# A change to a kernel

A Trainium2 kernel in Tile for eight cores. Each change is traced through the code before it is run; then its result is given, and at the end why.

## The kernel

This version passes the check below. Parts that the changes do not touch are left out, as marked.

~~~python
from contextlib import ExitStack
import ml_dtypes
import numpy as np
import concourse.bass as bass
from concourse import mybir
F32 = mybir.dt.float32
BF16 = mybir.dt.bfloat16
ACT = mybir.ActivationFunctionType
ALU = mybir.AluOpType
AX = mybir.AxisListType
GROUPS = [list(range(8))]
OK_LO, OK_HI = 1e-30, 1e20
ALLC = ("core_a", "core_b", "hbm")
def input_shard_spec():
    s = {k: (ALLC, None) for k in ("L0_ffn_w1", "L0_ffn_w2")}
    s.update({"L1_xattn_" + k: (ALLC, None) for k in ("Wq", "Wk", "Wv", "Wo")})
    return s
def kernel(tc, ins, outs):
    nc = tc.nc
    out = outs[0]
    par = (np.arange(128) // 16) % 2
    msk = np.stack([par == 0, par == 1], 1).astype(np.float32)
# ... lines 23 to 27 left out
    with ExitStack() as es:
        es.enter_context(tc.block(schedule_with_timeline_sim=True))
        P = es.enter_context(tc.sbuf_pool(name="main", bufs=1))
        WK = es.enter_context(tc.sbuf_pool(name="work", bufs=2))
        PT = es.enter_context(tc.sbuf_pool(name="pt", bufs=3))
        ps_s = es.enter_context(tc.psum_pool(name="ps_s", bufs=2))
        ps_t = es.enter_context(tc.psum_pool(name="ps_t", bufs=2))
        ps_m = es.enter_context(tc.psum_pool(name="ps_m", bufs=2))
        def sb(shape, dt, name):
            return P.tile(shape, dt, name=name)
        GW = sb([128, 8, 770], BF16, "GW")
        SW = sb([128, 770], BF16, "SW")
        OUT = sb([128, 1026], BF16, "OUT")
        GA = sb([128, 8, 512], BF16, "GA")
        GM = sb([64, 8, 256], BF16, "GM")
        OM = sb([64, 256], BF16, "OM")
        GB = sb([128, 8, 514], BF16, "GB")
        cc = es.enter_context(tc.collective(replica_groups=GROUPS, shared_outs=[GW[:], GA[:], GM[:], GB[:]], sems=6))
# ... lines 46 to 51 left out
        def load_w(eng, key):
            t = sb([128, 2, 256], BF16, "n_" + key)
            eng.dma_start(out=t[:], in_=ins[key][:, :].rearrange("(o p) c -> p o c", p=128))
            wn[key] = t
        def regs(eng):
            pid = eng.partition_id()
            j = eng.snap(pid // 2)
            odd = eng.snap(pid % 2)
            return dict(M0=eng.snap(pid * 64), H0=eng.snap(j * 896 + odd * 64 + 896), F0=eng.snap(j * 896 + odd * 512 + 512),
                        F1=eng.snap(j * 896 + odd * 512 + 640), cj=eng.snap(j * 128), cH=eng.snap(j * 896 + 896))
        def ld3(eng, dst, src):
            return eng.dma_start(out=dst, in_=src.rearrange("(t p) d -> p t d", p=128))
# ... lines 64 to 87 left out
        V = [sb([128, 5, 16, 17], BF16, f"V{l}") for l in range(2)]
# ... lines 89 to 97 left out
        VR = {"L0_xattn_bq": 0, "L1_xattn_bq": 1}
        BC = {"L0_xattn_bk": 0, "L1_xattn_bk": 2, "L1_xattn_bv": 4, "L0_ffn_b1": 6}
        bct = {k: sb([128, 256], BF16, "bc_" + k) for k in ("L0_xattn_bv", "L0_ffn_b2", "L1_xattn_bo")}
        rwn = sb([8, 256], BF16, "rwn")
        def row(key):
            nc.gpsimd.dma_start(out=vrow[0:1, VR[key], :], in_=ins[key][:].rearrange("(a p) -> a p", a=1))
        def brw(key):
            n = 8 if key == "L0_ffn_b1" else 2
            nc.gpsimd.dma_start(out=brow[BC[key]:BC[key] + n, :], in_=ins[key][:].rearrange("(g p) -> g p", p=128))
# ... lines 107 to 114 left out
        def late_small_loads():
            for k in BC:
                brw(k)
            for k in bct:
                if k != "L1_xattn_bo":
                    nc.gpsimd.dma_start(out=bct[k][:], in_=ins[k][:].unsqueeze(0).to_broadcast([128, 256]))
        def later_small_loads():
            nc.gpsimd.dma_start(out=bct["L1_xattn_bo"][:], in_=ins["L1_xattn_bo"][:].unsqueeze(0).to_broadcast([128, 256]))
            row("L1_xattn_bq")
            nc.gpsimd.dma_start(out=vrow[0:1, 2, 0:8], in_=ins["L1_ffn_router_b"][:].rearrange("(a p) -> a p", a=1))
            nc.gpsimd.dma_start(out=rwn[:], in_=ins["L1_ffn_router_w"][:, :])
        def ev(eng, out_, in_):
            if eng is nc.scalar:
                nc.scalar.copy(out_, in_)
            else:
                eng.tensor_copy(out_, in_)
        def transp_w(src, eng, name):
            dst = sb([128, 2, 256], BF16, name)
            pt = ps_t.tile([128, 2, 256], BF16, name="pt", tag="pt")
            for o in range(2):
                for c in range(2):
                    nc.tensor.transpose(pt[:, c, o * 128:(o + 1) * 128], src[:, o, c * 128:(c + 1) * 128], ident[:])
            ev(eng, dst[:], pt[:])
            return dst
# ... lines 139 to 141 left out
        ve = sb([128, 4, 4], F32, "ve")
        xnT = [sb([128, 2, 512], BF16, f"xnT{i}") for i in range(4)]
        def ln_stats(k, X, t):
            nc.vector.bn_stats(st[:, k, t, :], X[:, t, :])
            nc.vector.bn_aggr(mv[:, k, t, :], st[:, k, t, :])
        def ln_rest(k, X, tiles, eng):
            a, b = tiles[0], tiles[-1] + 1
            nc.vector.tensor_scalar(ve[:, k, a:b], mv[:, k, a:b, 1], 1e-5, None, ALU.add)
            pw = nc.gpsimd.tensor_tensor(rs[:, k, a:b], ve[:, k, a:b], mhalf[:, a:b], ALU.pow)
            xn = WK.tile([128, 4, 256], BF16, name="xn", tag="xn")
            pt = ps_t.tile([128, 2, len(tiles) * 128], BF16, name="pt", tag="pt")
            for i, t in enumerate(tiles):
                nc.vector.tensor_scalar(xn[:, t, :], X[:, t, :], mv[:, k, t, 0:1], rs[:, k, t:t + 1], ALU.subtract, ALU.mult)
                for c in range(2):
                    nc.tensor.transpose(pt[:, c, i * 128:(i + 1) * 128], xn[:, t, c * 128:(c + 1) * 128], ident[:])
            ev(eng, xnT[k][:, :, a * 128:b * 128], pt[:])
            return pw
        wT0 = {}
        def lhs_w(l, k, c, g):
            if l == 0:
                return wT0[k][:, c, g * 128:(g + 1) * 128]
            return WQK[:, c, ("Wq", "Wk").index(k), 128 * g:128 * g + 128]
        def rhs_w(l, k, c):
            if l == 0:
                return wT0[k][:, c, :]
            m = "Wq Wk Wv Wo".split().index(k)
            o = 512 + c * 128 + m * 32
            return GW[:, :, o:o + 32]
        al1 = sb([128, 8], F32, "al1")
        WQK = sb([128, 2, 2, 256], BF16, "WQK")
        cT = sb([128, 2, 640], BF16, "cT")
        KT = [[sb([128, 2, 640], BF16, f"KT{l}_{p}") for p in range(2)] for l in range(2)]
        Q = [sb([128, 2, 512], BF16, f"Q{l}") for l in range(2)]
        bkm = sb([128, 6], F32, "bkm")
        def make_cT(slots, eng):
            n = len(slots)
            pt = ps_t.tile([128, 2, n * 128], BF16, name="pt", tag="pt")
            for i, s in enumerate(slots):
                for c in range(2):
                    nc.tensor.transpose(pt[:, c, i * 128:(i + 1) * 128], ctx[:, s, c * 128:(c + 1) * 128], ident[:])
            ev(eng, cT[:, :, slots[0] * 128:(slots[0] + n) * 128], pt[:])
        def make_k0(slots):
            n = len(slots) * 128
            a = slots[0] * 128
            for g in range(2):
                pool, nm = (ps_m, "pm") if g == 0 else (ps_t, "pt")
                pm = pool.tile([128, 512], F32, name=nm, tag=nm)
                for c in range(2):
                    nc.tensor.matmul(pm[:, 0:n], lhs_w(0, "Wk", c, g), cT[:, c, a:a + n], start=c == 0, stop=c == 1)
                for p in range(2):
                    if g == 0:
                        nc.vector.tensor_scalar(KT[0][p][:, g, a:a + n], pm[:, 0:n], bcol[:, g:g + 1], msk4[:, p:p + 1], ALU.add, ALU.mult)
                    else:
                        nc.scalar.activation(KT[0][p][:, g, a:a + n], pm[:, 0:n], ACT.Identity, bias=bkm[:, 4 * p + g:4 * p + g + 1], scale=msk4[:, p:p + 1])
        def make_q(l, tiles, eng=None):
            n = len(tiles) * 128
            a = tiles[0] * 128
            pm = ps_m.tile([128, 2, n], F32, name="pm", tag="pm")
            br = vrow[:, VR[f"L{l}_xattn_bq"], :]
            for g in range(2):
                for c in range(2):
                    nc.tensor.matmul(pm[:, g, :], lhs_w(l, "Wq", c, g), xnT[2 * l][:, c, a:a + n], start=c == 0, stop=False)
                nc.tensor.matmul(pm[:, g, :], br[:, g * 128:(g + 1) * 128], ones5[:, 0:n], start=False, stop=True)
            ev(eng or nc.vector, Q[l][:, :, a:a + n], pm[:])
        def make_k(l, slots, eng):
            n = len(slots) * 128
            a = slots[0] * 128
            for g in range(2):
                pm = ps_m.tile([128, 512], F32, name="pm", tag="pm")
                for c in range(2):
                    nc.tensor.matmul(pm[:, 0:n], lhs_w(l, "Wk", c, g), cT[:, c, a:a + n], start=c == 0, stop=c == 1)
                bc = bcol[:, 2 * l + g:2 * l + g + 1]
                nc.vector.tensor_scalar(KT[l][0][:, g, a:a + n], pm[:, 0:n], bc, msk4[:, 0:1], ALU.add, ALU.mult)
                nc.scalar.activation(KT[l][1][:, g, a:a + n], pm[:, 0:n], ACT.Identity, bias=bkm[:, 2 * l + g:2 * l + g + 1], scale=msk4[:, 1:2])
        def make_k1(slots):
            n = len(slots) * 128
            a = slots[0] * 128
            for g in range(2):
                pm = ps_m.tile([128, 512], F32, name="pm", tag="pm")
                for c in range(2):
                    nc.tensor.matmul(pm[:, 0:n], lhs_w(1, "Wk", c, g), cT[:, c, a:a + n], start=c == 0, stop=c == 1)
                nc.vector.tensor_scalar(KT[1][0][:, g, a:a + n], pm[:, 0:n], bcol[:, 2 + g:3 + g], None, ALU.add)
            for p in (1, 0):
                nc.vector.tensor_scalar(KT[1][p][:, :, a:a + n], KT[1][0][:, :, a:a + n], msk4[:, p:p + 1], None, ALU.mult)
        def make_v(l, slots, eng):
            n = len(slots)
            pm = ps_m.tile([128, 2, 256], F32, name="pm", tag="pm")
            for i, s in enumerate(slots):
                for c in range(2):
                    nc.tensor.matmul(pm[:, i, :], cT[:, c, s * 128:(s + 1) * 128], rhs_w(l, "Wv", c), start=c == 0, stop=c == 1)
            ev(eng, V[l][:, slots[0]:slots[0] + n, :, 0:16], pm[:, 0:n, :].rearrange("p s (h d) -> p s h d", h=16))
        recs = sb([128, 2, 4, 16], F32, "recs")
        rec = [recs[:, l, :, :] for l in range(2)]
        def attn_scores(l, t):
            Pt = PT.tile([128, 4, 4, 128], BF16, name="Pt", tag="Pt")
            segs = ((0, 64, 0), (64, 64, 1)) if t == 0 else ((0, 128, t + 1),)
            for half in range(2):
                S = ps_s.tile([128, 2, 4, 128], F32, name="S", tag="S")
                if l == 0:
                    for s2 in range(2):
                        nc.tensor.matmul(S[:, s2, :, :], ident[:], MT[:, t, :].unsqueeze(1).to_broadcast([128, 4, 128]),
                                         start=True, stop=False, skip_group_check=True)
                for g in range(2):
# ... lines 245 to 256 left out
        def attn_av(l, t, Pt, segs, res_out):
            OB = ps_m.tile([128, 512], F32, name="pm", tag="pm")
            O = OB[:, 0:272].rearrange("p (h d) -> p h d", d=17)
            for h in range(16):
                s, p, g = (h % 8) // 2, h % 2, h // 8
                for (q0, qn, slot) in segs:
                    nc.tensor.matmul(O[q0:q0 + qn, h, :], Pt[:, s, g * 2 + p, q0:q0 + qn], V[l][:, slot, h, :], start=True, stop=True, skip_group_check=True)
            nc.vector.reciprocal(recs[:, l, t, :], O[:, :, 16])
            nc.vector.tensor_tensor(res_out, O[:, :, 0:16], recs[:, l, t, :].unsqueeze(2).to_broadcast([128, 16, 16]), ALU.mult)
        X = sb([128, 4, 256], F32, "X")
        Xb = sb([128, 4, 256], F32, "Xb")
        xbv = sb([128, 4, 256], F32, "xbv")
        MT = sb([128, 4, 128], BF16, "MT")
# ... lines 270 to 272 left out
        def sc(l, t):
            Ps[l, t] = attn_scores(l, t)
        def av0(t):
            Pt, segs = Ps[0, t]
            tmp = WK.tile([128, 16, 16], F32, name="tmp", tag="tmp")
            attn_av(0, t, Pt, segs, tmp[:])
            nc.gpsimd.tensor_tensor(X[:, t, :], tmp[:].rearrange("p h d -> p (h d)"), xbv[:, t, :], ALU.add)
# ... lines 280 to 282 left out
        def weight_prep():
            al = sb([128, 2], F32, "al")
            ah = sb([128, 2], BF16, "ah")
            pt = ps_t.tile([128, 2, 128], BF16, name="pt", tag="pt")
# ... lines 287 to 290 left out
            nc.vector.tensor_reduce(al[:, 1:2], w2n[:], AX.X, ALU.add, apply_absolute_value=True)
            nc.vector.tensor_scalar(al[:, 0:1], al[:, 0:1], 1.0 / 256, None, ALU.mult)
            nc.vector.tensor_copy(SW[:, 768:769], al[:, 0:1])
            nc.vector.tensor_tensor(SW[:, 769:770], al[:, 0:1], SW[:, 768:769], ALU.subtract)
            nc.vector.tensor_copy(ah[:, 0:1], al[:, 1:2])
            nc.vector.tensor_tensor(ah[:, 1:2], al[:, 1:2], ah[:, 0:1], ALU.subtract)
            pa = ps_t.tile([128, 2], F32, name="pt", tag="pt")
            nc.tensor.matmul(pa[:], quad[:], ah[:], start=True, stop=True)
            nc.vector.tensor_reduce(al[:, 1:2], pa[:], AX.X, ALU.add)
            nc.scalar.activation(w2s[:], w2n[:], ACT.Sign)
            nc.vector.tensor_scalar(w2s[:], w2s[:], al[:, 1:2], 1.0 / 1024, ALU.mult, ALU.mult)
        A, B = (0, 1), (2, 3)
        wT0["Wk"] = transp_w(wn["L0_xattn_Wk"], nc.scalar, "wk0T")
# ... lines 304 to 307 left out
        warm = ps_m.tile([128, 512], F32, name="pm", tag="pm")
# ... lines 309 to 314 left out
        pb = ps_t.tile([128, 14], BF16, name="pt", tag="pt")
        nc.tensor.transpose(pb[:, 0:2], brow0[:], ident[0:2, 0:2])
        nc.vector.tensor_copy(bcol[:, 0:2], pb[:, 0:2])
        nc.vector.tensor_scalar(bkm[:, 0:2], bcol[:, 0:2], msk4[:, 0:1], None, ALU.mult)
        nc.vector.tensor_scalar(bkm[:, 4:6], bcol[:, 0:2], msk4[:, 1:2], None, ALU.mult)
        pt = ps_t.tile([128, 4, 128], BF16, name="pt", tag="pt")
        for t in range(4):
# ... lines 322 to 329 left out
        make_k0((0, 1))
        nc.vector.tensor_scalar(MT[:], pt[:], 1.0, 40000.0, ALU.subtract, ALU.mult)
        ms = tc.manual_schedule(engines={mybir.EngineType.PE, mybir.EngineType.Activation, mybir.EngineType.DVE, mybir.EngineType.Pool})
        ms.__enter__()
        def ln_a(k, a, b):
            nc.vector.tensor_scalar(ve[:, k, a:b], mv[:, k, a:b, 1], 1e-5, None, ALU.add)
            nc.gpsimd.tensor_tensor(rs[:, k, a:b], ve[:, k, a:b], mhalf[:, a:b], ALU.pow)
        def new_xn():
            return WK.tile([128, 4, 256], BF16, name="xn", tag="xn")
        def ln_x(k, t, xn):
            nc.vector.tensor_scalar(xn[:, t, :], X[:, t, :], mv[:, k, t, 0:1], rs[:, k, t:t + 1], ALU.subtract, ALU.mult)
        def ln_t(pt, i, xn, t):
            for c in range(2):
                nc.tensor.transpose(pt[:, c, i * 128:(i + 1) * 128], xn[:, t, c * 128:(c + 1) * 128], ident[:])
        def pt_tile(shape, dt):
            return ps_t.tile(shape, dt, name="pt", tag="pt")
        def pm_new(pool=ps_m):
            nm = "pm" if pool is ps_m else "pt"
            return pool.tile([128, 512], F32, name=nm, tag=nm)
        def v_mm(l, slots, pool=ps_m):
            pm = pm_new(pool)
            for i, s in enumerate(slots):
                for c in range(2):
                    nc.tensor.matmul(pm[:, i * 256:i * 256 + 256], cT[:, c, s * 128:(s + 1) * 128], rhs_w(l, "Wv", c), start=c == 0, stop=c == 1)
            return pm
        def v_ev(l, slots, pm, eng):
            n = len(slots)
            ev(eng, V[l][:, slots[0]:slots[0] + n, :, 0:16], pm[:, 0:n * 256].rearrange("p (s h d) -> p s h d", s=n, h=16))
        def k_mm(slots, g, pool=ps_t):
            n = len(slots) * 128
            a = slots[0] * 128
            pm = pm_new(pool)
            for c in range(2):
                nc.tensor.matmul(pm[:, 0:n], lhs_w(1, "Wk", c, g), cT[:, c, a:a + n], start=c == 0, stop=c == 1)
            return pm
        def k_raw(slots, g, pm, eng):
            n = len(slots) * 128
            a = slots[0] * 128
            if eng is nc.vector:
                nc.vector.tensor_scalar(KT[1][0][:, g, a:a + n], pm[:, 0:n], bcol[:, 2 + g:3 + g], None, ALU.add)
            else:
                nc.scalar.activation(KT[1][0][:, g, a:a + n], pm[:, 0:n], ACT.Identity, bias=bcol[:, 2 + g:3 + g])
        def k_mask(slots, gs):
            n = len(slots) * 128
            a = slots[0] * 128
            for p in (1, 0):
                nc.vector.tensor_scalar(KT[1][p][:, gs, a:a + n], KT[1][0][:, gs, a:a + n], msk4[:, p:p + 1], None, ALU.mult)
        def av_mm(l, t, OB=None):
            Pt, segs = Ps[l, t]
            OB = OB or pm_new()
            O = OB[:, 0:272].rearrange("p (h d) -> p h d", d=17)
            for h in range(16):
                s, p, g = (h % 8) // 2, h % 2, h // 8
                for (q0, qn, slot) in segs:
                    nc.tensor.matmul(O[q0:q0 + qn, h, :], Pt[:, s, g * 2 + p, q0:q0 + qn], V[l][:, slot, h, :], start=True, stop=True, skip_group_check=True)
            return O
        def av_ev(l, t, O, dst):
            nc.vector.reciprocal(recs[:, l, t, :], O[:, :, 16])
            nc.vector.tensor_tensor(dst, O[:, :, 0:16], recs[:, l, t, :].unsqueeze(2).to_broadcast([128, 16, 16]), ALU.mult)
        def x_add(t, O):
            tmp = WK.tile([128, 16, 16], F32, name="tmp", tag="tmp")
            av_ev(0, t, O, tmp[:])
            nc.vector.tensor_tensor(X[:, t, :], tmp[:].rearrange("p h d -> p (h d)"), xbv[:, t, :], ALU.add)
        def h_mm(tiles, b, S=None):
            n = len(tiles) * 128
            a = tiles[0] * 128
            S = S or ps_s.tile([128, 2, 256], F32, name="S", tag="S")
            for k in range(2):
                for c in range(2):
                    nc.tensor.matmul(S[:, k, 0:n], GW[:, b + k, c * 128:(c + 1) * 128], xnT[1][:, c, a:a + n], start=c == 0, stop=c == 1)
            for k in range(2):
                nc.scalar.activation(hT[:, b + k, a:a + n], S[:, k, 0:n], ACT.Gelu, bias=bcol[:, 6 + b + k:7 + b + k], scale=al1[:, b + k:b + k + 1])
        def o_mm(t, pm=None, b0=0, b1=8):
            pm = pm or pm_new()
            for b in range(b0, b1):
                nc.tensor.matmul(pm[:, 0:256], hT[:, b, t * 128:(t + 1) * 128], GW[:, :, 256 + b * 32:256 + b * 32 + 32], start=b == 0, stop=b == 7)
            return pm
        def o_ev(t, pm):
            nc.vector.tensor_tensor(X[:, t, :], Xb[:, t, :], pm[:, 0:256], ALU.add)
            ln_stats(2, X, t)
        def pre_add(tiles, bias):
            for t in tiles:
                nc.gpsimd.tensor_tensor(Xb[:, t, :], X[:, t, :], bias, ALU.add)
        def q_mm(tiles, g, pm):
            n = len(tiles) * 128
            a = tiles[0] * 128
            for c in range(2):
                nc.tensor.matmul(pm[:, g * 256:g * 256 + n], lhs_w(1, "Wq", c, g), xnT[2][:, c, a:a + n], start=c == 0, stop=False)
            nc.tensor.matmul(pm[:, g * 256:g * 256 + n], vrow[:, 1, g * 128:(g + 1) * 128], ones5[:, 0:n], start=False, stop=True)
        def s_tile(t, half, fill=0):
            S = ps_s.tile([128, 2, 4, 128], F32, name="S", tag="S")
            for i in range(fill):
                nc.tensor.matmul(S[:, i % 2, :, :], ident[:], ones5[:], start=True, stop=True, skip_group_check=True)
            return S
        def s_half(t, half, S=None):
            if half == 0:
                Pt = PT.tile([128, 4, 4, 128], BF16, name="Pt", tag="Pt")
                Ps[1, t] = (Pt, ((0, 64, 0), (64, 64, 1)) if t == 0 else ((0, 128, t + 1),))
            Pt, segs = Ps[1, t]
            S = S or s_tile(t, half)
            s_half_mm(t, half, S)
            s_half_exp(t, half, S)
        def s_half_mm(t, half, S):
            if half == 0 and (1, t) not in Ps:
                Ps[1, t] = (PT.tile([128, 4, 4, 128], BF16, name="Pt", tag="Pt"), ((0, 128, t + 1),))
            Pt, segs = Ps[1, t]
            for g in range(2):
                for (q0, qn, slot) in segs:
                    for p in range(2):
                        for s2 in range(2):
                            s = half * 2 + s2
                            nc.tensor.matmul(
                                S[:, s2, g * 2 + p, q0:q0 + qn],
                                KT[1][p][32 * s:32 * s + 32, g, slot * 128:slot * 128 + 128],
                                Q[1][32 * s:32 * s + 32, g, t * 128 + q0:t * 128 + q0 + qn],
                                start=True, stop=True, skip_group_check=True)
        def s_half_exp(t, half, S):
            nc.scalar.activation(Ps[1, t][0][:, half * 2:half * 2 + 2, :, :], S[:], ACT.Exp, scale=0.25)
        def at_t(at):
            pt = pt_tile([128, 2, 128], BF16)
            for c in range(2):
                nc.tensor.transpose(pt[:, c, :], at[:, c * 128:(c + 1) * 128], ident[:])
            return pt
        def at_ev(pt):
            aT = WK.tile([128, 2, 128], BF16, name="aT", tag="aT")
            nc.vector.tensor_copy(aT[:], pt[:])
            return aT
        def wo_mm(aT, pool=ps_m):
            pm = pm_new(pool)
            for c in range(2):
                nc.tensor.matmul(pm[:, 0:256], aT[:, c, :], rhs_w(1, "Wo", c), start=c == 0, stop=c == 1)
            return pm
        def at_new(t, O):
            at = WK.tile([128, 256], BF16, name="at", tag="at")
            av_ev(1, t, O, at[:].rearrange("p (h d) -> p h d", h=16))
            return at
        WQK_done = []
        def k0_mm(slots, g, out_):
            a = slots[0] * 128
            n = len(slots) * 128
            for c in range(2):
                nc.tensor.matmul(out_, lhs_w(0, "Wk", c, g), cT[:, c, a:a + n], start=c == 0, stop=c == 1)
        def k0_ev(slots, g, src, eng):
            a = slots[0] * 128
            n = len(slots) * 128
            for p in range(2):
                dst = KT[0][p][:, g, a:a + n]
                if eng is nc.vector:
                    nc.vector.tensor_scalar(dst, src, bcol[:, g:g + 1], msk4[:, p:p + 1], ALU.add, ALU.mult)
                else:
                    nc.scalar.activation(dst, src, ACT.Identity, bias=bkm[:, 4 * p + g:4 * p + g + 1], scale=msk4[:, p:p + 1])
        def s0_mm(t, half):
            s0_rest(t, half, s0_new(t, half))
        def s0_new(t, half):
            if half == 0:
                Ps[0, t] = (PT.tile([128, 4, 4, 128], BF16, name="Pt", tag="Pt"), ((0, 64, 0), (64, 64, 1)) if t == 0 else ((0, 128, t + 1),))
            S = ps_s.tile([128, 2, 4, 128], F32, name="S", tag="S")
            for s2 in range(2):
                nc.tensor.matmul(S[:, s2, :, :], ident[:], MT[:, t, :].unsqueeze(1).to_broadcast([128, 4, 128]),
                                 start=True, stop=False, skip_group_check=True)
            return S
        def s0_rest(t, half, S):
            for g in range(2):
                for (q0, qn, slot) in Ps[0, t][1]:
                    for p in range(2):
                        for s2 in range(2):
                            s = half * 2 + s2
                            nc.tensor.matmul(S[:, s2, g * 2 + p, q0:q0 + qn], KT[0][p][32 * s:32 * s + 32, g, slot * 128:slot * 128 + 128],
                                             Q[0][32 * s:32 * s + 32, g, t * 128 + q0:t * 128 + q0 + qn], start=False, stop=True, skip_group_check=True)
            nc.scalar.activation(Ps[0, t][0][:, half * 2:half * 2 + 2, :, :], S[:], ACT.Exp, scale=0.25)
# ... lines 500 to 502 left out
        wT0["Wv"] = wv0T
        ptv = pt_tile([128, 2, 256], BF16)
        for o in range(2):
            for c in range(2):
                nc.tensor.transpose(ptv[:, c, o * 128:(o + 1) * 128], wn["L0_xattn_Wv"][:, o, c * 128:(c + 1) * 128], ident[:])
        nc.scalar.copy(wv0T[:], ptv[:])
        xn = new_xn()
        for t in (2, 3):
            nc.vector.tensor_scalar(xn[:, t, :], xb[:, t, :], mv[:, 0, t, 0:1], rs[:, 0, t:t + 1], ALU.subtract, ALU.mult)
        S00 = [s0_new(0, 0), None]
        pk2 = pm_new()
        for g in range(2):
            k0_mm((2,), g, pk2[:, g * 128:g * 128 + 128])
        s0_rest(0, 0, S00[0])
        ptc = ps_m.tile([128, 2, 256], BF16, name="pm", tag="pm")
# ... lines 518 to 523 left out
        s0_mm(0, 1)
        pkg = [pm_new(ps_t) for _ in range(2)]
        for g in range(2):
            k0_mm((3, 4), g, pkg[g][:, 0:256])
        k0_ev((3, 4), 0, pkg[0][:, 0:256], nc.vector)
        k0_ev((3, 4), 1, pkg[1][:, 0:256], nc.scalar)
        ptb = ps_m.tile([128, 2, 256], BF16, name="pm", tag="pm")
        ln_t(ptb, 0, xn, 2)
        ln_t(ptb, 1, xn, 3)
        nc.vector.tensor_copy(xnT[0][:, :, 256:512], ptb[:])
        s0_mm(1, 0)
        ptw = ps_m.tile([128, 4, 128], BF16, name="pm", tag="pm")
# ... lines 536 to 540 left out
        for c in range(2):
            nc.vector.tensor_copy(SW[:, 256:512].rearrange("p (q c o) -> p c q o", q=4, c=2)[:, c, :, :],
                                  ptw[:, 2 + c, :].rearrange("p (o q) -> p q o", q=4))
        cc.remote_dma_broadcast_einops(GW[:], SW[:], remote_sem=cc.sems[0], repeat="R p f -> S p R f")
        gw_send = cc.last_trigger
        s0_mm(1, 1)
        pqb = pm_new()
        for g in range(2):
            for c in range(2):
                nc.tensor.matmul(pqb[:, g * 256:g * 256 + 256], lhs_w(0, "Wq", c, g), xnT[0][:, c, 256:512], start=c == 0, stop=False)
            nc.tensor.matmul(pqb[:, g * 256:g * 256 + 256], vrow[:, 0, g * 128:(g + 1) * 128], ones5[:, 0:256], start=False, stop=True)
        nc.vector.tensor_copy(Q[0][:, :, 256:512], pqb[:].rearrange("p (g n) -> p g n", g=2))
        pv01 = v_mm(0, (0, 1), ps_t)
        v_ev(0, (0, 1), pv01, nc.scalar)
        pv2 = v_mm(0, (2,))
        v_ev(0, (2,), pv2, nc.vector)
        s0_mm(2, 0)
        O0 = av_mm(0, 0, pm_new(ps_t))
        nc.vector.reciprocal(recs[:, 0, 0, :], O0[:, :, 16])
        tmps = [WK.tile([128, 16, 16], F32, name="tmp", tag="tmp") for _ in range(2)]
        def norm(t, O):
            nc.vector.tensor_tensor(tmps[t % 2][:], O[:, :, 0:16], recs[:, 0, t, :].unsqueeze(2).to_broadcast([128, 16, 16]), ALU.mult)
        def resid(t):
            nc.vector.tensor_tensor(X[:, t, :], tmps[t % 2][:].rearrange("p h d -> p (h d)"), xbv[:, t, :], ALU.add)
        O1 = av_mm(0, 1, pm_new(ps_t))
        s0_mm(2, 1)
        norm(0, O0)
        nc.vector.reciprocal(recs[:, 0, 1, :], O1[:, :, 16])
        resid(0)
        norm(1, O1)
        nc.vector.bn_stats(st[:, 1, 0, :], X[:, 0, :])
        resid(1)
# ... lines 573 to 577 left out
        s0_mm(3, 0)
        pb = pt_tile([128, 14], BF16)
        nc.tensor.transpose(pb[:], brow[:], ident[0:14, 0:14])
        nc.vector.tensor_copy(bcol[:, 2:14], pb[:, 2:14])
# ... lines 582 to 585 left out
        rwT = sb([128, 2, 8], BF16, "rwT")
        xn = new_xn()
        ln_x(1, 0, xn)
        ln_x(1, 1, xn)
        O2 = av_mm(0, 2)
        nc.vector.reciprocal(recs[:, 0, 2, :], O2[:, :, 16])
        pt = pt_tile([128, 2, 256], BF16)
        ln_t(pt, 0, xn, 0)
        ln_t(pt, 1, xn, 1)
        Sh = ps_s.tile([128, 2, 256], F32, name="S", tag="S")
        for _ in range(2):
            nc.tensor.matmul(Sh[:].rearrange("p k n -> p (k n)"), ident[:], ones5[:], start=True, stop=True, skip_group_check=True)
        O3 = av_mm(0, 3)
        nc.vector.tensor_copy(xnT[1][:, :, 0:256], pt[:])
        cc.wait_inc(cc.sems[0], 16, acquire=[GW[:]])
        E1 = [sb([128, 2, 1024], BF16, f"e1_{e}") for e in range(8)]
        E2 = [sb([128, 8, 256], BF16, f"e2_{e}") for e in range(8)]
        for e in range(8):
            for dst, key in ((E1[e], "L1_ffn_experts_inter"), (E2[e], "L1_ffn_experts_out")):
                d = nc.sync.dma_start(out=dst[:], in_=ins[key][e, :, :].rearrange("(k p) i -> p k i", p=128))
                tc.add_manual_dep(d.ins, gw_send.ins.name, mybir.DependencyInfo(mybir.DependencyClass.Sync, mybir.DependencyReason.DATA), reason="weights exchange first")
        tmps = [WK.tile([128, 16, 16], F32, name="tmp", tag="tmp") for _ in range(2)]
# ... lines 608 to 610 left out
        h_mm(A, 2)
        nc.vector.reciprocal(recs[:, 0, 3, :], O3[:, :, 16])
        resid(2)
        norm(3, O3)
        nc.vector.bn_stats(st[:, 1, 2, :], X[:, 2, :])
        resid(3)
# ... lines 617 to 629 left out
        for c in range(2):
            nc.vector.tensor_scalar(bvb[:, c, :], ones[:], bcol[:, 4 + c:5 + c], None, ALU.mult)
        pk = k_mm((0, 1, 2), 0)
        k_raw((0, 1, 2), 0, pk, nc.scalar)
        xn = new_xn()
        ln_x(1, 2, xn)
        ln_x(1, 3, xn)
        pcb = pm_new()
        for c in range(2):
            nc.tensor.matmul(pcb[:, 0:256], bvb[:, c, :], rhs_w(1, "Wo", c), start=c == 0, stop=c == 1)
        po0 = o_mm(0, None, 0, 4)
        pt = pt_tile([128, 2, 256], BF16)
        ln_t(pt, 0, xn, 2)
        ln_t(pt, 1, xn, 3)
        nc.vector.tensor_copy(xnT[1][:, :, 256:512], pt[:])
        o_mm(0, po0, 4, 8)
        h_mm(B, 0)
# ... lines 647 to 655 left out
        h_mm(B, 4)
        pv = v_mm(1, (0, 1), ps_t)
        h_mm(B, 6)
        nc.scalar.activation(tdum[:, 1:2], hT[:, 7, 511:512], ACT.Exp)
        prw = pt_tile([128, 2, 8], BF16)
        for c in range(2):
            nc.tensor.transpose(prw[:, c, :], rwn[0:8, c * 128:(c + 1) * 128], ident[0:8, 0:8])
# ... lines 663 to 671 left out
        k_raw((3, 4), 1, pkb, nc.scalar)
        xn = new_xn()
        ln_x(2, 0, xn)
        ln_x(2, 1, xn)
        k_raw((0, 1, 2), 1, pk, nc.vector)
        k_mask((0, 1, 2), slice(1, 2))
        pt = pt_tile([128, 2, 256], BF16)
        ln_t(pt, 0, xn, 0)
        ln_t(pt, 1, xn, 1)
        po2 = o_mm(2, None, 0, 5)
        nc.vector.tensor_copy(xnT[2][:, :, 0:256], pt[:])
        pq = pm_new(ps_t)
        for g in range(2):
            q_mm(A, g, pq)
        nc.scalar.copy(Q[1][:, :, 0:256], pq[:].rearrange("p (g n) -> p g n", g=2))
        o_mm(2, po2, 5, 8)
        def fill(dst, n):
            for _ in range(n):
                nc.tensor.matmul(dst, ident[:], ones5[:], start=True, stop=True, skip_group_check=True)
        def mul(t, O):
            at = WK.tile([128, 256], BF16, name="at", tag="at")
            nc.vector.tensor_tensor(at[:].rearrange("p (h d) -> p h d", h=16), O[:, :, 0:16], recs[:, 1, t, :].unsqueeze(2).to_broadcast([128, 16, 16]), ALU.mult)
            return at
        def rcp(t, O):
            nc.vector.reciprocal(recs[:, 1, t, :], O[:, :, 16])
        def out_add(t, pw):
            nc.vector.tensor_tensor(OUT[:, t * 256:t * 256 + 256], Xb[:, t, :], pw[:, 0:256], ALU.add)
        s_half(0, 0)
        s_half(0, 1)
        po3 = o_mm(3)
        nc.vector.tensor_tensor(X[:, 2, :], Xb[:, 2, :], po2[:, 0:256], ALU.add)
        nc.vector.bn_stats(st[:, 2, 2, :], X[:, 2, :])
        k_mask((3, 4), slice(0, 2))
        nc.vector.bn_aggr(mv[:, 2, 2, :], st[:, 2, 2, :])
        s_half(1, 0)
        nc.vector.tensor_tensor(X[:, 3, :], Xb[:, 3, :], po3[:, 0:256], ALU.add)
        pv2 = v_mm(1, (2,), ps_t)
        nc.vector.bn_stats(st[:, 2, 3, :], X[:, 3, :])
        O0 = av_mm(1, 0)
        nc.vector.bn_aggr(mv[:, 2, 3, :], st[:, 2, 3, :])
        ln_a(2, 2, 4)
        v_ev(1, (2,), pv2, nc.vector)
        pv = v_mm(1, (3, 4))
        rcp(0, O0)
        s_half(1, 1)
        v_ev(1, (3, 4), pv, nc.scalar)
        at0 = mul(0, O0)
        xn = new_xn()
        ln_x(2, 2, xn)
        pta = ps_s.tile([128, 2, 128], BF16, name="S", tag="S")
        for c in range(2):
            nc.tensor.transpose(pta[:, c, :], at0[:, c * 128:(c + 1) * 128], ident[:])
        pt = pt_tile([128, 2, 256], BF16)
        pq = pm_new(ps_t)
        ln_t(pt, 0, xn, 2)
        aT = at_ev(pta)
        ln_x(2, 3, xn)
        fill(pq[:], 1)
        pw0 = wo_mm(aT)
        ln_t(pt, 1, xn, 3)
        nc.scalar.copy(xnT[2][:, :, 256:512], pt[:])
        nc.vector.tensor_tensor(X[:, 0, :], Xb[:, 0, :], pw0[:, 0:256], ALU.add)
        ln_stats(3, X, 0)
        ln_a(3, 0, 1)
        fill(pq[:], 1)
        q_mm(B, 0, pq)
        q_mm(B, 1, pq)
        nc.scalar.copy(Q[1][:, :, 256:512], pq[:].rearrange("p (g n) -> p g n", g=2))
        nc.gpsimd.tensor_copy(OUT[:, 0:256], X[:, 0, :])
        pre_add(B, cb2[:])
        s20 = s_tile(2, 0, 2)
        s_half(2, 0, s20)
        O1 = av_mm(1, 1)
        s_half(2, 1)
        xn = new_xn()
        ln_x(3, 0, xn)
        rcp(1, O1)
        pt3 = pt_tile([128, 2, 128], BF16)
        plt = pm_new(ps_t)
        pl = plt[:, 0:8]
        fill(plt[:], 1)
        ln_t(pt3, 0, xn, 0)
        nc.vector.tensor_copy(xnT[3][:, :, 0:128], pt3[:])
        at1 = mul(1, O1)
        xT3 = xnT[3]
        cc.remote_dma_broadcast_einops(GA[64:128, :, 0:256], OUT[64:128, 0:256], remote_sem=cc.sems[5], repeat="R p f -> S p R f")
        cc.wait_inc(cc.sems[5], 16, acquire=[GA[64:128, :, 0:256]])
        GX = (1, 3, 5, 7)
        xg = sb([128, 2, 4, 64], BF16, "xg")
        gt = sb([128, 8, 64], BF16, "gt")
        he4 = [a[:].rearrange("p c (b t) -> p c b t", t=64) for a in (Q[0], xnT[2], xnT[0], xnT[1])]
        he = [he4[e // 2][:, e % 2, :, :] for e in range(8)]
        def e_mm(e, dst):
            for b in range(8):
                for c in range(2):
                    rhs = xg[:, c, GX.index(e), :] if e in GX else xT3[:, c, 0:64]
                    nc.tensor.matmul(dst[:, b, :], E1[e][:, c, b * 128:(b + 1) * 128], rhs, start=c == 0, stop=c == 1)
        def e_ev(e, src):
            if e in GX:
                nc.scalar.activation(he[e], src, ACT.Relu)
            else:
                nc.vector.scalar_tensor_tensor(he[e], src, 0.0, gt[:, e, :].unsqueeze(1).to_broadcast([128, 8, 64]), ALU.max, ALU.mult)
        def e_tile():
            return ps_s.tile([128, 2, 8, 64], F32, name="S", tag="S")
        nc.tensor.matmul(pl[0:64, :], ones[:, 0:64], vrow[:, 2, 0:8], start=True, stop=False)
        s30 = s_tile(3, 0)
        s_half_mm(3, 0, s30)
        for c in range(2):
            nc.tensor.matmul(pl[0:64, :], xT3[:, c, 0:64], rwT[:, c, :], start=False, stop=c == 1)
        nmx = sb([64, 1], F32, "nmx")
        nc.vector.tensor_reduce(nmx[:], pl[0:64, :], AX.X, ALU.max, negate=True)
        we = sb([64, 8], F32, "we")
        web = sb([64, 8], BF16, "web")
        wsum = sb([64, 1], F32, "wsum")
        nc.scalar.activation(we[:], pl[0:64, :], ACT.Exp, bias=nmx[:], accum_out=wsum[:])
        s_half_exp(3, 0, s30)
        e0t = pm_new()
        p0 = e0t[:].rearrange("p (b t) -> p b t", t=64)
        e_mm(0, p0)
        pt1 = at_t(at1)
        nc.vector.tensor_copy(web[:], we[:])
        aT1 = at_ev(pt1)
        s31 = s_tile(3, 1)
        s_half_mm(3, 1, s31)
        pw = pt_tile([128, 8, 64], F32)
        for e in range(8):
            nc.tensor.matmul(pw[:, e, :], web[:, e:e + 1].to_broadcast([64, 128]), ident[0:64, 0:64], start=True, stop=True)
        nc.scalar.copy(gt[:], pw[:])
        s_half_exp(3, 1, s31)
        pw1 = wo_mm(aT1, ps_t)
        out_add(1, pw1)
        cc.remote_dma_broadcast_einops(GA[:, :, 256:512], OUT[:, 256:512], remote_sem=cc.sems[1], repeat="R p f -> S p R f")
        cc.wait_inc(cc.sems[1], 16, acquire=[GA[:, :, 256:512]])
        O2 = av_mm(1, 2)
        rcp(2, O2)
        p24 = e_tile()
        e_mm(2, p24[:, 0, :, :])
        at2 = mul(2, O2)
        e_ev(0, p0)
        e_mm(4, p24[:, 1, :, :])
        pt2 = at_t(at2)
        aT2 = at_ev(pt2)
        for c in range(2):
            nc.vector.tensor_tensor(xg[:, c, :, :], gt[:, 1:8:2, :], xT3[:, c, 0:64].unsqueeze(1).to_broadcast([128, 4, 64]), ALU.mult)
        p61 = e_tile()
        e_mm(6, p61[:, 0, :, :])
        O3 = av_mm(1, 3)
        pw2 = wo_mm(aT2, ps_t)
        e_ev(2, p24[:, 0, :, :])
        e_mm(1, p61[:, 1, :, :])
        rcp(3, O3)
        out_add(2, pw2)
        cc.remote_dma_broadcast_einops(GB[:, :, 0:256], OUT[:, 512:768], remote_sem=cc.sems[2], repeat="R p f -> S p R f")
        cc.wait_inc(cc.sems[2], 16, acquire=[GB[:, :, 0:256]])
        at3 = mul(3, O3)
        e_ev(4, p24[:, 1, :, :])
        e_ev(1, p61[:, 1, :, :])
        po = ps_m.tile([128, 2, 64], F32, name="pm", tag="pm")
        def moe_o(e, first=False, last=False):
            for b in range(8):
                for d in range(2):
                    nc.tensor.matmul(po[:, d, :], E2[e][:, b, d * 128:(d + 1) * 128], he[e][:, b, :],
                                     start=first and b == 0, stop=last and b == 7, skip_group_check=True)
        moe_o(0, first=True)
        pt3 = at_t(at3)
        aT3 = at_ev(pt3)
        e_ev(6, p61[:, 0, :, :])
        moe_o(2)
        pw3 = wo_mm(aT3, ps_t)
        out_add(3, pw3)
        p35 = e_tile()
        e_mm(3, p35[:, 0, :, :])
        e_mm(5, p35[:, 1, :, :])
        wok = sb([64, 8], F32, "wok")
        nc.vector.tensor_scalar(wok[:], we[:], 1e-36, None, ALU.is_ge)
        nc.vector.tensor_reduce(OUT[0:64, 1025:1026], wok[:], AX.X, ALU.min)
        okc = sb([128, 128], F32, "okc")
        rf = recs[:].rearrange("p l t h -> p (l t h)")
        nc.gpsimd.tensor_scalar(okc[:], rf, OK_LO, OK_HI, ALU.max, ALU.min)
        nc.vector.tensor_tensor(okc[:], okc[:], rf, ALU.is_equal)
        nc.vector.tensor_reduce(OUT[:, 1024:1025], okc[:], AX.X, ALU.min)
        cc.remote_dma_broadcast_einops(GB[:, :, 256:514], OUT[:, 768:1026], remote_sem=cc.sems[4], repeat="R p f -> S p R f")
        cc.wait_inc(cc.sems[4], 16, acquire=[GB[:, :, 256:514]])
        nc.vector.reciprocal(wsum[:], wsum[:])
        moe_o(4)
        e_ev(3, p35[:, 0, :, :])
        e_ev(5, p35[:, 1, :, :])
        moe_o(1)
        p7 = ps_s.tile([128, 8, 64], F32, name="S", tag="S")
        e_mm(7, p7)
        e_ev(7, p7[:])
        for e in (6, 3, 5):
            moe_o(e)
        pf = ps_t.tile([128, 16], F32, name="pt", tag="pt")
        nc.tensor.matmul(pf[0:1, 0:16].rearrange("p (r k) -> p r k", k=2), ones[:, 0:1], GB[:, :, 512:514], start=True, stop=True)
        nok = sb([1, 1], F32, "nok")
        bad = sb([1, 1], mybir.dt.int32, "bad")
        nc.vector.tensor_reduce(nok[:], pf[0:1, 0:16], AX.X, ALU.add)
        nc.vector.tensor_scalar(bad[:], nok[:], 2047.5, None, ALU.is_lt)
        moe_o(7, last=True)
        o2 = out[:, :, :].rearrange("b s d -> (b s) d")
        oT = sb([128, 2, 64], BF16, "oT")
        nc.vector.tensor_copy(oT[:], po[:])
        pt = ps_t.tile([64, 2, 128], BF16, name="pt", tag="pt")
        for d in range(2):
            nc.tensor.transpose(pt[:, d, :], oT[:, d, :], ident[:])
        nc.vector.scalar_tensor_tensor(OM[:], pt[:].rearrange("p d c -> p (d c)"), wsum[:], X[0:64, 0, :], ALU.mult, ALU.add)
        cc.remote_dma_broadcast_einops(GM[:], OM[:], remote_sem=cc.sems[3], repeat="R p f -> S p R f")
        cc.wait_inc(cc.sems[3], 16, acquire=[GM[:]])
        ms.__exit__(None, None, None)
        ob = o2[512:4096, :].rearrange("(j b p) d -> b p j d", j=4, p=128)
        hs = o2[512:4096, :].rearrange("(j b p) d -> b p j d", j=4, p=64)[6:8]
        for odd in range(2):
            nc.sync.dma_start(out=hs[odd], in_=GA[64:128, odd:8:2, 0:256])
        for odd in range(2):
            nc.sync.dma_start(out=ob[4 * odd], in_=GA[:, odd:8:2, 256:512])
        for t in range(2):
            for odd in range(2):
                nc.sync.dma_start(out=ob[4 * odd + 1 + t], in_=GB[:, odd:8:2, t * 256:t * 256 + 256])
        nc.sync.dma_start(out=o2[0:512, :].rearrange("(r p) d -> p r d", p=64), in_=GM[:])
        flag = nc.values_load(bad[0:1, 0:1], min_val=0, max_val=1)
        def exact_batch(b, FB):
            row0 = b * 128
            def fb(shape, dt, name):
                return FB.tile(shape, dt, name="f_" + name)
            xbb, cbb, mbb = fb([128, 256], BF16, "x"), fb([128, 256], BF16, "c"), fb([128, 128], BF16, "m")
            nc.sync.dma_start(out=xbb[:], in_=x2[bass.ds(row0, 128), :])
            nc.sync.dma_start(out=cbb[:], in_=c2[bass.ds(row0, 128), :])
            nc.sync.dma_start(out=mbb[:], in_=m2[bass.ds(row0, 128), :])
            Xf = xbv[:, 0, :]
            nc.vector.tensor_copy(Xf, xbb[:])
            mf = fb([128, 128], F32, "mf")
            nc.vector.tensor_scalar(mf[:], mbb[:], 1.0, 40000.0, ALU.subtract, ALU.mult)
            fst, fmv, fve, frs = fb([128, 6], F32, "st"), fb([128, 2], F32, "mv"), fb([128, 1], F32, "ve"), fb([128, 1], F32, "rs")
            fxn, fxT, fcT = fb([128, 256], BF16, "xn"), fb([128, 2, 128], BF16, "xT"), fb([128, 2, 128], BF16, "cT")
            fQ, fK, fV = fb([128, 2, 128], BF16, "Q"), [fb([128, 2, 128], BF16, f"K{p}") for p in range(2)], fb([128, 256], BF16, "V")
            fS = X[:].rearrange("p t (a k) -> p (t a) k", k=128)
            fP, fPT = (xnT[i][:].rearrange("p c (a k) -> p (c a) k", k=128) for i in range(2))
            fmx, fat, fhT = fb([128, 8], F32, "mx"), xbv[:, 1, :], hT[:, :, 0:128]
            fatb = fb([128, 256], BF16, "atb")
            def tr2(dst, src):
                pt = ps_t.tile([128, 2, 128], BF16, name="pt", tag="pt")
                for c in range(2):
                    nc.tensor.transpose(pt[:, c, :], src[:, c * 128:(c + 1) * 128], ident[:])
                nc.vector.tensor_copy(dst[:], pt[:])
            def ln():
                nc.vector.bn_stats(fst[:], Xf)
                nc.vector.bn_aggr(fmv[:], fst[:])
                nc.gpsimd.tensor_scalar(fve[:], fmv[:, 1:2], 1e-5, None, ALU.add)
                nc.gpsimd.tensor_tensor(frs[:], fve[:], mhalf[:, 0:1], ALU.pow)
                nc.vector.tensor_scalar(fxn[:], Xf, fmv[:, 0:1], frs[:], ALU.subtract, ALU.mult)
                tr2(fxT, fxn)
            def pm_tile():
                return ps_m.tile([128, 512], F32, name="pm", tag="pm")
            def attention(l):
# ... lines 927 to 933 left out
                for g in range(2):
                    for c in range(2):
                        nc.tensor.matmul(pm[:, g * 128:g * 128 + 128], lhs_w(l, "Wk", c, g), fcT[:, c, :], start=c == 0, stop=c == 1)
                    for p in range(2):
                        nc.vector.tensor_scalar(fK[p][:, g, :], pm[:, g * 128:g * 128 + 128], bcol[:, 2 * l + g:2 * l + g + 1], msk4[:, p:p + 1], ALU.add, ALU.mult)
                pm = pm_tile()
                for c in range(2):
                    nc.tensor.matmul(pm[:, 0:256], fcT[:, c, :], rhs_w(l, "Wv", c), start=c == 0, stop=c == 1)
                nc.vector.tensor_copy(fV[:], pm[:, 0:256])
                O = pm_tile()
                for half in range(2):
                    S = ps_s.tile([128, 2, 4, 128], F32, name="S", tag="S")
# ... lines 946 to 952 left out
                    if l == 0:
                        nc.vector.tensor_tensor(fS, S8, mf[:].unsqueeze(1).to_broadcast([128, 8, 128]), ALU.add)
                    else:
                        nc.vector.tensor_copy(fS, S8)
                    nc.vector.tensor_reduce(fmx[:], fS, AX.X, ALU.max)
                    nc.vector.tensor_tensor(fS, fS, fmx[:].unsqueeze(2).to_broadcast([128, 8, 128]), ALU.subtract)
                    nc.scalar.activation(fS, fS, ACT.Exp, scale=0.25)
                    nc.vector.tensor_reduce(fmx[:], fS, AX.X, ALU.add)
                    nc.vector.reciprocal(fmx[:], fmx[:])
                    nc.vector.tensor_tensor(fP, fS, fmx[:].unsqueeze(2).to_broadcast([128, 8, 128]), ALU.mult)
                    pt = ps_t.tile([128, 8, 128], BF16, name="pt", tag="pt")
                    for i in range(8):
# ... lines 965 to 1007 left out
            nc.vector.reciprocal(fws[:], fws[:])
            nc.vector.tensor_scalar(fw[:], fw[:], fws[:], None, ALU.mult)
            nc.vector.tensor_scalar(fsel[:], fw[:], 0.0, None, ALU.is_gt)
            nc.vector.tensor_copy(fselb[:], fsel[:])
# ... lines 1012 to 1016 left out
            nc.vector.tensor_scalar(fcn[:], fcn[:], 512.5, None, ALU.is_lt)
            nc.vector.tensor_tensor(fw[:], fw[:], fcn[:], ALU.mult)
            we1, we2, fwe = E1[0], E2[0], fb([128, 1], F32, "we")
            with tc.For_i(0, 8, 1) as e:
# ... lines 1021 to 1029 left out
                for hb in range(8):
                    nc.tensor.matmul(pm[:, 0:256], fhT[:, hb, :], we2[:, hb, :], start=hb == 0, stop=hb == 7)
                nc.vector.scalar_tensor_tensor(Xf, pm[:, 0:256], fwe[:], Xf, ALU.mult, ALU.add)
            ob_ = fb([128, 256], BF16, "o")
            nc.vector.tensor_copy(ob_[:], Xf)
# ... lines 1035 to 1037 left out
        with tc.If(flag > 0):
            nc.gpsimd.affine_select(out=upper[:], in_=ones[:], compare_op=ALU.is_ge, fill=0.0, base=0, pattern=[[1, 128]], channel_multiplier=-1)
            nc.vector.memset(carry[:], 0.0)
            with tc.sbuf_pool(name="exact", bufs=1) as FB:
# ... lines 1042 to 1044 left out
~~~

## The check

Each version is built for the chip and then run in the instruction-level simulator with its race detector on. The run must end, and the outputs must be finite and agree with the reference within bounds. A version can fail by a data race, a semaphore race, a deadlock, NaN or inf, wrong values, a read of memory that it has not written, or a refusal by the build. The simulator fills memory that was never written with NaN and refuses most reads of bytes that still belong to an earlier tile. Tile gives a tile its slot at its first write; tiles of one tag take their slots in the order in which the code first writes them, while other ready work may be reordered; a deadlock over slots is found when the kernel is built. The race detector takes semaphore waits and drains, with what follows from them, as order. Queue order serves between TensorE's matmuls and transposes, except in the row-tile case below; on another engine it does not order a compute instruction's write after an earlier compute instruction's read, whatever the distance. It also counts as data races, when nothing orders them, two engines on one PSUM bank and 32-partition quadrant, reads included; two matmuls from different row tiles of one tiling mode into one bank and quadrant; and two Pool instructions in which different Q7 cores both read or both write the same 16 partitions, the cores being counted from each operand's start partition. A wait on an engine's compute instruction covers its earlier compute instructions. Most reads of SBUF or PSUM bytes last written under another tensor's name are refused, padding included.

## Change 1, to the kernel above

~~~diff
--- before.py
+++ after.py
@@ -739,20 +739,6 @@
         nc.scalar.copy(Q[1][:, :, 256:512], pq[:].rearrange("p (g n) -> p g n", g=2))
         nc.gpsimd.tensor_copy(OUT[:, 0:256], X[:, 0, :])
         pre_add(B, cb2[:])
-        s20 = s_tile(2, 0, 2)
-        s_half(2, 0, s20)
-        O1 = av_mm(1, 1)
-        s_half(2, 1)
-        xn = new_xn()
-        ln_x(3, 0, xn)
-        rcp(1, O1)
-        pt3 = pt_tile([128, 2, 128], BF16)
-        plt = pm_new(ps_t)
-        pl = plt[:, 0:8]
-        fill(plt[:], 1)
-        ln_t(pt3, 0, xn, 0)
-        nc.vector.tensor_copy(xnT[3][:, :, 0:128], pt3[:])
-        at1 = mul(1, O1)
         xT3 = xnT[3]
         cc.remote_dma_broadcast_einops(GA[64:128, :, 0:256], OUT[64:128, 0:256], remote_sem=cc.sems[5], repeat="R p f -> S p R f")
         cc.wait_inc(cc.sems[5], 16, acquire=[GA[64:128, :, 0:256]])
@@ -773,9 +759,17 @@
                 nc.vector.scalar_tensor_tensor(he[e], src, 0.0, gt[:, e, :].unsqueeze(1).to_broadcast([128, 8, 64]), ALU.max, ALU.mult)
         def e_tile():
             return ps_s.tile([128, 2, 8, 64], F32, name="S", tag="S")
+        xn = new_xn()
+        ln_x(3, 0, xn)
+        pt3 = pt_tile([128, 2, 128], BF16)
+        plt = pm_new(ps_t)
+        pl = plt[:, 0:8]
         nc.tensor.matmul(pl[0:64, :], ones[:, 0:64], vrow[:, 2, 0:8], start=True, stop=False)
-        s30 = s_tile(3, 0)
-        s_half_mm(3, 0, s30)
+        ln_t(pt3, 0, xn, 0)
+        nc.vector.tensor_copy(xnT[3][:, :, 0:128], pt3[:])
+        s_half(2, 0)
+        s21 = s_tile(2, 1)
+        s_half_mm(2, 1, s21)
         for c in range(2):
             nc.tensor.matmul(pl[0:64, :], xT3[:, c, 0:64], rwT[:, c, :], start=False, stop=c == 1)
         nmx = sb([64, 1], F32, "nmx")
@@ -784,48 +778,57 @@
         web = sb([64, 8], BF16, "web")
         wsum = sb([64, 1], F32, "wsum")
         nc.scalar.activation(we[:], pl[0:64, :], ACT.Exp, bias=nmx[:], accum_out=wsum[:])
-        s_half_exp(3, 0, s30)
+        s_half_exp(2, 1, s21)
         e0t = pm_new()
         p0 = e0t[:].rearrange("p (b t) -> p b t", t=64)
         e_mm(0, p0)
-        pt1 = at_t(at1)
+        O1 = av_mm(1, 1)
         nc.vector.tensor_copy(web[:], we[:])
-        aT1 = at_ev(pt1)
-        s31 = s_tile(3, 1)
-        s_half_mm(3, 1, s31)
+        s30 = s_tile(3, 0)
+        s_half_mm(3, 0, s30)
+        rcp(1, O1)
         pw = pt_tile([128, 8, 64], F32)
         for e in range(8):
             nc.tensor.matmul(pw[:, e, :], web[:, e:e + 1].to_broadcast([64, 128]), ident[0:64, 0:64], start=True, stop=True)
+        at1 = mul(1, O1)
         nc.scalar.copy(gt[:], pw[:])
-        s_half_exp(3, 1, s31)
+        s_half_exp(3, 0, s30)
+        p21 = e_tile()
+        pt1 = at_t(at1)
+        e_mm(2, p21[:, 0, :, :])
+        aT1 = at_ev(pt1)
+        for c in range(2):
+            nc.vector.tensor_tensor(xg[:, c, :, :], gt[:, 1:8:2, :], xT3[:, c, 0:64].unsqueeze(1).to_broadcast([128, 4, 64]), ALU.mult)
+        e_ev(0, p0)
         pw1 = wo_mm(aT1, ps_t)
         out_add(1, pw1)
+        cc.remote_dma_broadcast_einops(GA[64:128, :, 0:256], OUT[64:128, 0:256], remote_sem=cc.sems[5], repeat="R p f -> S p R f")
+        cc.wait_inc(cc.sems[5], 16, acquire=[GA[64:128, :, 0:256]])
         cc.remote_dma_broadcast_einops(GA[:, :, 256:512], OUT[:, 256:512], remote_sem=cc.sems[1], repeat="R p f -> S p R f")
         cc.wait_inc(cc.sems[1], 16, acquire=[GA[:, :, 256:512]])
+        e_mm(1, p21[:, 1, :, :])
         O2 = av_mm(1, 2)
+        e_ev(2, p21[:, 0, :, :])
+        e_ev(1, p21[:, 1, :, :])
+        s31 = s_tile(3, 1)
+        s_half_mm(3, 1, s31)
+        s_half_exp(3, 1, s31)
         rcp(2, O2)
-        p24 = e_tile()
-        e_mm(2, p24[:, 0, :, :])
+        p43 = e_tile()
+        e_mm(4, p43[:, 0, :, :])
         at2 = mul(2, O2)
-        e_ev(0, p0)
-        e_mm(4, p24[:, 1, :, :])
         pt2 = at_t(at2)
+        e_mm(3, p43[:, 1, :, :])
         aT2 = at_ev(pt2)
-        for c in range(2):
-            nc.vector.tensor_tensor(xg[:, c, :, :], gt[:, 1:8:2, :], xT3[:, c, 0:64].unsqueeze(1).to_broadcast([128, 4, 64]), ALU.mult)
-        p61 = e_tile()
-        e_mm(6, p61[:, 0, :, :])
+        e_ev(4, p43[:, 0, :, :])
+        e_ev(3, p43[:, 1, :, :])
+        pw2 = wo_mm(aT2, ps_t)
         O3 = av_mm(1, 3)
-        pw2 = wo_mm(aT2, ps_t)
-        e_ev(2, p24[:, 0, :, :])
-        e_mm(1, p61[:, 1, :, :])
-        rcp(3, O3)
         out_add(2, pw2)
         cc.remote_dma_broadcast_einops(GB[:, :, 0:256], OUT[:, 512:768], remote_sem=cc.sems[2], repeat="R p f -> S p R f")
         cc.wait_inc(cc.sems[2], 16, acquire=[GB[:, :, 0:256]])
+        rcp(3, O3)
         at3 = mul(3, O3)
-        e_ev(4, p24[:, 1, :, :])
-        e_ev(1, p61[:, 1, :, :])
         po = ps_m.tile([128, 2, 64], F32, name="pm", tag="pm")
         def moe_o(e, first=False, last=False):
             for b in range(8):
@@ -833,15 +836,16 @@
                     nc.tensor.matmul(po[:, d, :], E2[e][:, b, d * 128:(d + 1) * 128], he[e][:, b, :],
                                      start=first and b == 0, stop=last and b == 7, skip_group_check=True)
         moe_o(0, first=True)
+        moe_o(2)
         pt3 = at_t(at3)
         aT3 = at_ev(pt3)
-        e_ev(6, p61[:, 0, :, :])
-        moe_o(2)
+        p65 = e_tile()
+        e_mm(6, p65[:, 0, :, :])
         pw3 = wo_mm(aT3, ps_t)
         out_add(3, pw3)
-        p35 = e_tile()
-        e_mm(3, p35[:, 0, :, :])
-        e_mm(5, p35[:, 1, :, :])
+        e_mm(5, p65[:, 1, :, :])
+        e_ev(6, p65[:, 0, :, :])
+        e_ev(5, p65[:, 1, :, :])
         wok = sb([64, 8], F32, "wok")
         nc.vector.tensor_scalar(wok[:], we[:], 1e-36, None, ALU.is_ge)
         nc.vector.tensor_reduce(OUT[0:64, 1025:1026], wok[:], AX.X, ALU.min)
@@ -854,13 +858,11 @@
         cc.wait_inc(cc.sems[4], 16, acquire=[GB[:, :, 256:514]])
         nc.vector.reciprocal(wsum[:], wsum[:])
         moe_o(4)
-        e_ev(3, p35[:, 0, :, :])
-        e_ev(5, p35[:, 1, :, :])
         moe_o(1)
         p7 = ps_s.tile([128, 8, 64], F32, name="S", tag="S")
         e_mm(7, p7)
         e_ev(7, p7[:])
-        for e in (6, 3, 5):
+        for e in (3, 6, 5):
             moe_o(e)
         pf = ps_t.tile([128, 16], F32, name="pt", tag="pt")
         nc.tensor.matmul(pf[0:1, 0:16].rearrange("p (r k) -> p r k", k=2), ones[:, 0:1], GB[:, :, 512:514], start=True, stop=True)
~~~

### Trace

1. Hunks in the diff's order.
 - Hunk 1 (line 739) deletes the `s20`/`s_half(2, 0, s20)`, `O1`, `s_half(2, 1)`, `xn`, `pt3`, `plt`, `pl`, `at1` block. The context lines stay: `xT3 = xnT[3]`, then the send into `GA[64:128, :, 0:256]` on `cc.sems[5]` and its `wait_inc`.
 - Hunk 2 (759) puts `xn`, `pt3`, `plt`, `pl`, `s_half(2, 0)` and `s21` after `e_tile`. Tags: xn, pt, S, Pt.
 - Hunk 3 (784) reorders scores, experts and attention outputs with `s30`, `p21`, `s31`, `p43`, and moves the `xg` write. It adds a send into `GA[64:128, :, 0:256]` on `cc.sems[5]` with a `wait_inc` of 16.
 - Hunk 4 (833) moves `moe_o(2)` and replaces `p35` by `p65`.
 - Hunk 5 (854) drops `e_ev(3)` and `e_ev(5)` from here and makes the last loop `(3, 6, 5)`.

2. Hunk 1, names. Are `pl`, `pt3`, `at1`, `O1` set before use? `pl = plt[:, 0:8]` stands in hunk 2 before `nc.tensor.matmul(pl[0:64, :], ...)`. `O1 = av_mm(1, 1)` precedes `rcp(1, O1)` and `at1 = mul(1, O1)`, and `at_t(at1)` follows. `xT3 = xnT[3]` is only a handle; the tile is written by `tensor_copy(xnT[3][:, :, 0:128], pt3[:])` before the router matmuls. The names close.

3. Hunk 2, the pt tag (2 slots). The first writes are `plt` (bias matmul), then `pt3` (`ln_t`). Their predecessors `pt` and `pq` were emptied by ScalarE copies into `xnT[2]` and `Q[1]`, both issued earlier. `plt` is one bank and `pt3` another, so the open accumulation group in `pl` is not disturbed by the transposes clearing bits of their own bank. The removed `fill(plt[:], 1)` wrote only warm-up data, and the bias matmul has `start=True`. No fault here.

4. Hunks 2 and 3, the S tag (2 slots of two banks). The order is s20, s21, s30, p21, s31, p43, p65, p7.
 - s30 takes s20's slot, freed by the exp inside `s_half(2, 0)`.
 - p21 takes s21's, freed by `s_half_exp(2, 1, s21)`, ahead of the `gt` copy on ScalarE.
 - s31 takes s30's, freed by `s_half_exp(3, 0, s30)`, which is before `e_ev(1)` on ScalarE.
 - p43 takes p21's, freed by `e_ev(2)` on VectorE and `e_ev(1)` on ScalarE, both written before `e_mm(4)`.
 - p65 takes s31's, and p7 takes p43's, freed by `e_ev(4)` and `e_ev(3)`.
 Does any freeing instruction wait on a later TensorE instruction? `e_ev(1)` needs `e_mm(1)`, which needs `xg`, which needs `gt` and `xT3`; all come earlier. No cycle.

5. The pm tag (2 slots): e0t, O1, O2, O3, po. O2 takes O1's slot, freed by `mul(1, O1)`; `e_ev(0, p0)`, which frees e0t, comes later on VectorE and needs `gt`, copied from `pw`. `pw` was written by TensorE before O2. O3 takes e0t's slot, freed by `e_ev(0, p0)`; po takes O2's, freed by `mul(2, O2)`. The pt tag continues pw, pt1, pw1, pt2, pw2, pt3, pw3, each over a slot whose reader is earlier. The order holds.

6. PSUM banks of the pairs: `p21[:, 0]` is 8*64*4 = 2048 bytes, exactly one bank. `e_mm(1)` into half 1 may run beside VectorE's read of half 0 in another bank. The same holds for p43 and p65. Closed by the shape `[128, 2, 8, 64]` in F32.

7. The `he` buffers. `he[2]` and `he[3]` lie in `xnT[2]`, whose last reader is `q_mm(B, 1, pq)`. `he[0]` and `he[1]` lie in `Q[0]`, last read in layer 0. `he[4]` to `he[7]` lie in `xnT[0]` and `xnT[1]`, read before. Is each `he[e]` written before `moe_o(e)`? `e_ev` 0, 2, 4, 1, 3, 6, 5, 7 all precede their `moe_o`. All eight run once: 0, 2, 4, 1, 3, 6, 5, 7, with `last=True` on 7. Nothing is lost.

8. Hunk 3, semaphores. Sends per semaphore: 0 for GW, 1 for `GA[:, :, 256:512]`, 2 and 4 for GB, 3 for GM, each one send and one `wait_inc`. For `cc.sems[5]` the kept pair is still in place after `xT3 = xnT[3]`, and the added lines
 `cc.remote_dma_broadcast_einops(GA[64:128, :, 0:256], OUT[64:128, 0:256], remote_sem=cc.sems[5], ...)`
 `cc.wait_inc(cc.sems[5], 16, ...)`
 make a second pair. So two rounds share one semaphore. A round brings 16 from eight cores, 2 from each.

9. Can the first wait be met by the wrong increments? Take core A waiting for its first 16. Core B has received all eight first-round sends, passes its own wait, and later issues its second send. B's wait says what landed at B; it says nothing of what landed at A. Core C's first send may have reached B and still be on its way to A. Then A's semaphore holds 14 from the other seven, and B's second send adds 2: 16. A's wait passes with C's data missing, and C's late 2 counts toward round two.

10. Does anything between the rounds order this? The other collective waits between the two are none: the sends on semaphores 1, 2, 4 and 3 all come after the added pair. The GW exchange on semaphore 0 is before both. Local Tile dependencies on GA and OUT order each core's own instructions only. Even if B's second send waits for the full landing of B's first, C's stays unordered with it. The Trainium skill's page on DMA warns of this: two DMAs in flight on one semaphore let a later DMA's early completions fill the count an earlier one is waited for. It asks for one semaphore per in-flight slot.

11. Consequences for data. Both rounds carry the same bytes, as `OUT[64:128, 0:256]` is not rewritten between them, so values would stay right. The two writes of the same GA bytes at a peer could also count as an unordered pair if the sender does not wait for its remote landing; the printed lines do not show that. The semaphore fault needs no such assumption.

12. Weighing. Slots, banks, names and expert order all close. The certain structural fault is the duplicate use of `cc.sems[5]`: increments of different rounds from different cores can meet one wait. A data race on GA rows 64 to 127 comes second, as it depends on the send's local completion. The forecast is a semaphore race.

Verdict before the run: it fails with a semaphore race (chance of passing: 5 in 100).

### Result

The version failed with a data race.

~~~text
concourse.bass_interp.WorkerRaceCondition: Worker process crashed during simulation: 1 (exit code 1), 2 (exit code 1), 3 (exit code 1), 4 (exit code 1), 5 (exit code 1), 6 (exit code 1), 7 (exit code 1), 8 (exit code 1)
Worker 1 raised bass_rust.RaceCondition: Multi-core race on GA_116: prior op issued by core 7, current op issued by core 7 (detected on core 0)
WRITE(GA_116) without proper synchronization with prior op WRITE(GA_116) that updates collective_5_88 to 6, but this WRITE only waited on collective_5_88 >= 0.
Prior Instruction I-1002 :  PL RemoteDMABroadcastHostgenTriggerAnt wait:S[Pool_88]>=19 out=[dt.bfloat16@GA_116_set+262144:[[4096, 64], [512, 8], [1, 256]]] in=[dt.bfloat16@OUT_115_set+65664:[[1026, 64], [1, 256]]] contiguous_bytes=512 remote_sem=106 remote_sem_name=collective_5_88 local_sem_update=SyncUpdate(sync_type='semaphore', id=129, ant_name='DMAHOSTGEN2_88', update_mode='sem-add-imm', update_value=16, update_reg=None) src_stride_d=0 src_stride_i=262144 src_stride_j=0 dst_stride_s=1024 dst_stride_i=262144 dst_stride_j=0 dim_i=64 dim_j=1 dst_shared=False cce=0 cce_dtype=0 replica_group_si [cut]
Current Instruction I-1131 :  PL RemoteDMABroadcastHostgenTriggerAnt wait:S[DMAHOSTGEN2_88]>=16 out=[dt.bfloat16@GA_116_set+262144:[[4096, 64], [512, 8], [1, 256]]] in=[dt.bfloat16@OUT_115_set+65664:[[1026, 64], [1, 256]]] contiguous_bytes=512 remote_sem=106 remote_sem_name=collective_5_88 local_sem_update=SyncUpdate(sync_type='semaphore', id=130, ant_name='DMAHOSTGEN3_88', update_mode='sem-add-imm', update_value=16, update_reg=None) src_stride_d=0 src_stride_i=262144 src_stride_j=0 dst_stride_s=1024 dst_stride_i=262144 dst_stride_j=0 dim_i=64 dim_j=1 dst_shared=False cce=0 cce_dtype=0 replica [cut]
Prior Instruction Traceback:
File "kernel.py", line 743, in kernel
cc.remote_dma_broadcast_einops(GA[64:128, :, 0:256], OUT[64:128, 0:256], remote_sem=cc.sems[5], repeat="R p f -> S p R f")
~~~

## Trying a fix

Steps 8 and 11 found this: I-1002 and I-1131, both sent by core 7, write GA_116 on core 0, raising collective_5_88, the second waiting only for >= 0. One send must go; dropping the earlier pair keeps the change's new place.

~~~diff
--- before.py
+++ after.py
@@ -741,6 +741,4 @@
         pre_add(B, cb2[:])
         xT3 = xnT[3]
-        cc.remote_dma_broadcast_einops(GA[64:128, :, 0:256], OUT[64:128, 0:256], remote_sem=cc.sems[5], repeat="R p f -> S p R f")
-        cc.wait_inc(cc.sems[5], 16, acquire=[GA[64:128, :, 0:256]])
         GX = (1, 3, 5, 7)
         xg = sb([128, 2, 4, 64], BF16, "xg")
~~~

One push per core then writes GA[64:128, :, 0:256], and eight senders adding 2 give exactly the announced 16. Its source is still filled by the earlier Pool copy, and the store of GA follows the remaining wait. The risk is a fault in the reordered scores and experts that the first one hid; the slot orders of S, pm and pt, recounted, show no cycle. Chance of passing: 88 in 100.

The patched version passed the check.

The run confirms that one push per core into `GA[64:128, :, 0:256]` passes, in the simulator and not on a chip. The patch cures the fault and adds no order. It drops the earlier call, but this does not put the send behind the layer 1 work above `out_add(1, pw1)`: that work runs on other engines, and in Pool's order the kept send still comes next after `pre_add(B, cb2[:])`. The added pair could have been deleted instead. "One send must go" is too strong: an answer from every peer, waited for before the second push, would also order the two.

## Why change 1 failed

The rule comes from the message: a second write of a peer's bytes must be ordered after the first one's landing there. A default `cc.wait_inc` gives no such order, and the sender's local count did not satisfy the detector. Before the change a single push needed none. `OUT[:, 0:256]` is written once, before both sends, so on a chip this harms no value that the printed code shows; only the checker objects.

The trace in hindsight. Step 12 went wrong, and step 11 stopped short. Step 8 found the duplicated pair, and step 11 named the double write, but set it aside: "if the sender does not wait for its remote landing; the printed lines do not show that". Step 12 ranked the data race second "as it depends on the send's local completion"; I-1131 did wait on I-1002's local semaphore, and the pair was reported all the same. B's wait before its second send says, as step 9 has it, what landed at B and nothing of what landed at A. No printed line carries core 0's landing back to core 7, and that was enough to forecast a data race. The first read of a core's own `GA[64:128, :, 0:256]` is the final store through `hs`, which follows both declarations and so waits for 32, a count that only all sixteen pushes can fill. I-1131, which also writes those rows, prints a wait on I-1002's local semaphore. Step 8's count of one send each on semaphores 0 to 4 holds.

To carry over. When a moved remote send leaves its old copy behind, compare the destination slices: two pushes into the same peer bytes need an order that reaches the peer, and a default `cc.wait_inc` gives only this core's own accesses one.
